# A change to a kernel

A Trainium2 kernel in raw Bass. Each change is traced through the code before it is run; then its result is given, and at the end why.

## The inputs

The reference program's inputs, by name, type and shape:

~~~text
x: float32 [128, 64, 384]
adj: float32 [128, 64, 64]
L0_gnn_W_left: float32 [2, 384, 384]
L0_gnn_W_right: float32 [2, 384, 384]
L0_gnn_W_lin: float32 [2, 384, 384]
L0_gnn_b_lin: float32 [2, 384]
L0_gnn_ln_a: float32 [2, 384]
L0_gnn_ln_b: float32 [2, 384]
L1_gnn_Wl: float32 [2, 384, 384]
L1_gnn_bl: float32 [2, 384]
L1_gnn_Ws: float32 [2, 384, 384]
L1_gnn_bs: float32 [2, 384]
L1_gnn_Wr: float32 [2, 384, 384]
L1_gnn_br: float32 [2, 384]
L1_gnn_ln_w: float32 [2, 384]
L1_gnn_ln_b: float32 [2, 384]
~~~

## The kernel

This version passes the check below. Parts that the changes do not touch are left out, as marked.

~~~python
import numpy as np
import concourse.bass as bass
from concourse import mybir
from contextlib import ExitStack
F32 = mybir.dt.float32
F32R = mybir.dt.float32r
ALU = mybir.AluOpType
ACT = mybir.ActivationFunctionType
AX = mybir.AxisListType
GRAPHS, NODES, D = 128, 64, 384
LAYERS = 2
P = 128
# ... lines 13 to 24 left out
class Plan:
    def __init__(self, body, last, head, skips):
        self.jobs, self.body, self.last = len(body), body, last
        self.ahead = body.index(head[0]) if head else len(body)
        self.behind = len(body) - self.ahead - len(head)
        assert body[self.ahead:self.ahead + len(head)] == head
# ... lines 31 to 34 left out
        for which, steps in (("body", (body, body)), ("last", (body, last))):
# ... lines 36 to 47 left out
        which = "last" if isinstance(step, int) and step == STEPS - 1 else "body"
# ... lines 49 to 86 left out
def network0(nc, core, x, x_t, adj, adj_t, w_left, w_right, w_lin_t, b_lin, ln_a, ln_b, mid, out):
# ... lines 88 to 104 left out
    with ctx:
# ... lines 106 to 123 left out
        half, mhalf = core.half, sb("mhalf", [P, GT])
# ... lines 125 to 127 left out
        scratch, scratch2 = sb("scratch", [P, 8]), sb("scratch2", [P, 4, GT])
# ... lines 129 to 252 left out
        def _(pe):
# ... lines 254 to 256 left out
            pe.wait_ge(bank_full, jobs.ahead)
# ... lines 258 to 434 left out
        def _(pool):
# ... lines 436 to 440 left out
            pool.memset(scratch2[:, :, :], 0.0).then_inc(u_added, 2)
            pool.memset(mhalf[:, :], -0.5).then_inc(made, 1)
# ... lines 443 to 450 left out
            def carry_wait(k):
                pool.tensor_tensor(scratch2[:, k, :], half[:, :], half[:, :], ALU.mult)
# ... lines 453 to 455 left out
            def masks(it, g):
# ... lines 457 to 460 left out
                carry_wait(g)
# ... lines 462 to 471 left out
            def mask_exp(it, l, g):
                n = it * INST + (l * PAIR + g)
                for k in range(2):
                    pool.wait_ge(e_done, n * 2 + (k + 1))
                    pool.tensor_tensor(E[:, 2 * k:2 * k + 2, :], E[:, 2 * k:2 * k + 2, :], AT[g][:, 2 * k:2 * k + 2, :],
                                       ALU.mult).then_inc(p_done, 1)
# ... lines 478 to 489 left out
            def final_deviation(it, g):
                pool.wait_ge(var2_ready, it * PAIR + (g + 1))
                pool.tensor_tensor(RS[g][:, :], VE[:, :], mhalf[:, :], ALU.pow).then_inc(rs_ready, 1)
# ... lines 493 to 531 left out
        def _(dve):
# ... lines 533 to 541 left out
            dve.memset(scratch[:, 0:1], 0.0).then_inc(drained, CREDIT + jobs.ahead)
# ... lines 543 to 546 left out
            dve.memset(scratch[:, 5:6], 0.0).then_inc(bank_full, jobs.ahead)
# ... lines 548 to 575 left out
            def mask_scores(it, l, g, part):
# ... lines 577 to 581 left out
                for k in part:
                    dve.wait_ge(u_full, n * 2 + (k + 1))
                    dve.tensor_tensor(UM[k][:, :, :, :].rearrange("p t s i -> p (t s i)"), ubank[k][:, :],
                                      SM[g][:, 2 * k:2 * k + 2, :, :].rearrange("p t s i -> p (t s i)"),
                                      ALU.mult).then_inc(u_masked, 1)
# ... lines 587 to 590 left out
            def statistics(now, it, l, g):
                if l == 0:
                    dve.wait_ge(stored[g], it * 16 + 16)
                for t0 in range(0, GT, 2):
# ... lines 595 to 600 left out
                    for t in pair:
                        step(dve.tensor_scalar(WS[:, t:t + 1], ps[t][:, D:D + 1], 1e-10, 1e-3, ALU.add, ALU.mult))
# ... lines 603 to 608 left out
                    for t in pair:
# ... lines 610 to 613 left out
                        dve.scalar_tensor_tensor(O[g][:, t, :], ps[t][:, 0:D], MV[:, t, 0:1], gain[l],
                                                 ALU.subtract, ALU.mult).then_inc(drained, 1)
            def factors(now, it, l, g):
                dve.wait_ge(sd_ready, it * INST + (l * PAIR + g + 1))
                own(now, step(dve.scalar_tensor_tensor(FC[:, :], SD[:, :], float(np.sqrt(D / (D - 1.0))), WS[:, :], ALU.mult, ALU.add)))
                own(now, step(dve.reciprocal(FC[:, :], FC[:, :])))
                dve.wait_ge(drained, jobs.drained(("C", l, g, GT - 1), combined(it, l, g)))
            def scale(l, g, tiles):
                s = {}
                for t in tiles:
                    ins = dve.scalar_tensor_tensor(O[g][:, t, :], O[g][:, t, :], FC[:, t:t + 1], beta[l], ALU.mult, ALU.add)
# ... lines 625 to 639 left out
            def final_statistics(now, it, g, s):
# ... lines 641 to 647 left out
                dve.tensor_scalar(scratch[:, 2 + g:3 + g], FC[:, 0:1], 0.0, None, ALU.mult)
# ... lines 649 to 652 left out
            def minus_mean(it, g):
                dve.wait_ge(rs_ready, it * PAIR + (g + 1))
                dve.scalar_tensor_tensor(NB[g][:, :], MV2[:, :, 0], -1.0, RS[g][:, :], ALU.mult, ALU.mult).then_inc(nb_ready, 1)
# ... lines 656 to 726 left out
    def first_mean(dve):
        dve.wait_ge(rs_ready, GROUPS - 1)
        dve.scalar_tensor_tensor(NB[0][:, :], MV2[:, :, 0], -1.0, RS[0][:, :], ALU.mult, ALU.mult).then_inc(nb_ready, 1)
# ... lines 730 to 732 left out
    def last_statistics(dve, pair, done):
# ... lines 734 to 737 left out
        for t in pair:
            dve.tensor_scalar(WS[:, t:t + 1], ps[t][:, D:D + 1], 1e-10, 1e-3, ALU.add, ALU.mult).then_inc(f_done, 1)
# ... lines 740 to 742 left out
        for t in pair:
# ... lines 744 to 747 left out
            dve.scalar_tensor_tensor(O[1][:, t, :], ps[t][:, 0:D], MV[:, t, 0:1], gain[LAST[0]],
                                     ALU.subtract, ALU.mult).then_inc(drained, 1)
    def last_scale(dve, done):
        dve.wait_ge(sd_ready, STEPS * INST)
        dve.wait_ge(f_done, done)
        dve.scalar_tensor_tensor(FC[:, :], SD[:, :], float(np.sqrt(D / (D - 1.0))), WS[:, :], ALU.mult, ALU.add).then_inc(f_done, 1)
# ... lines 754 to 757 left out
        for t in range(GT):
            dve.scalar_tensor_tensor(O[1][:, t, :], O[1][:, t, :], FC[:, t:t + 1], beta[LAST[0]],
                                     ALU.mult, ALU.add).then_inc(f_done, 1)
# ... lines 761 to 764 left out
def network1(nc, core, carried_over, x, b_upper, b_self, b_lower, ln_w, ln_b, out):
# ... lines 766 to 783 left out
    with ctx:
# ... lines 785 to 808 left out
        mhalf = sb("mhalf", [P, GT])
# ... lines 810 to 813 left out
        scratch, scratch2 = sb("scratch", [P, 12]), sb("scratch2", [P, 4, GT])
# ... lines 815 to 821 left out
        em_done, es_done, dg_done, p_hi, p_lo = (
            sem(n) for n in ("em_done", "es_done", "dg_done", "p_hi", "p_lo"))
# ... lines 824 to 892 left out
        def _(pe):
            pe.wait_ge(bank_full, jobs.ahead)
# ... lines 895 to 946 left out
            def body(it, first=False, last=False):
                for k in range(INST):
                    l, g = divmod(k, PAIR)
                    ahead = (it + (k == INST - 1), *following(k))
# ... lines 951 to 959 left out
                    if following(k)[0]:
                        head(*ahead)
                    project(it, l, g, 3, (LOWER, SELF))
                    if on:
                        score_parts(*ahead)
                    combine(it, l, g, range(0, 1))
                    if on:
                        scores(*ahead)
# ... lines 968 to 979 left out
        def _(act):
# ... lines 981 to 1003 left out
                for t in range(GT):
                    for q in range(2):
                        own = slice(q * NODES, (q + 1) * NODES)
                        ins = act.activation(E[own, t, :], high[own, t, own], ACT.Exp, scale=TEMPER, bias=NT[own, t:t + 1],
                                             accum_out=Z[g][own, t:t + 1])
                ins.then_inc(z_done, 1)
            def deviations(it, l, g):
                act.wait_ge(nm_ready, it * INST + (l * PAIR + g + 1))
                for t in range(GT):
                    ins = act.activation(HS[:, t, :], O[g][:, t, :], ACT.Square, bias=NM[:, t:t + 1], scale=1.0,
                                         accum_out=VS[:, t:t + 1])
                ins.then_inc(dev_done, 1)
            def last_deviations(it, l, g):
                act.wait_ge(nm_ready, it * INST + (l * PAIR + g + 1))
                for t in range(GT):
                    act.activation(HS[:, t, :], O[g][:, t, :], ACT.Square, bias=NM[:, t:t + 1], scale=1.0,
                                   accum_out=VS[:, t:t + 1]).then_inc(sq_done, 1)
            def normalise_half(i, tiles):
                act.wait_ge(nb_half, i + 1)
                for t in tiles:
                    act.activation(O[1][:, t, :], O[1][:, t, :], ACT.Identity, bias=NB[1][:, t:t + 1],
                                   scale=RS[1][:, t:t + 1]).then_inc(o_half[i], 1)
            def split_r(it, l, g, t, which=(UPPER, LOWER)):
                for m in which:
                    act.wait_ge(drained, jobs.drained(("R", l, g, (t, m)), it))
                    act.activation(HL[0][:, m, t, 0:D], HB[:, (2 * t + m) % SLOTS, :], ACT.Copy).then_inc(hl_hi, 1)
            def split_p(it, l, g):
                pl, pg = divmod((l * PAIR + g - 1) % INST, PAIR)
                act.wait_ge(em_done, it * INST + (l * PAIR + g + 2))
                act.wait_ge(bank_full, jobs.done(("C", pl, pg, GT - 1), it - (l == 0 and g == 0)))
                act.activation(PR[0][:, :, :, :], EM[:, :, :, :], ACT.Copy).then_inc(p_hi, 1)
            def normalise(it, g):
                act.wait_ge(nb_ready, it * PAIR + (g + 2))
                for t in range(GT):
                    ins = act.activation(O[g][:, t, :], O[g][:, t, :], ACT.Identity, bias=NB[g][:, t:t + 1], scale=RS[g][:, t:t + 1])
                ins.then_inc(o_out, 1)
            def body(it, first=False, last=False):
                for k in range(INST):
                    l, g = divmod(k, PAIR)
                    ahead = (it + (k == INST - 1), *following(k))
                    on = not (last and k == INST - 1)
                    split_r(it, l, g, 0)
                    split_r(it, l, g, 1)
                    if k == 0 and first:
                        split_x(0, 1, first=True)
                    split_p(it, l, g)
                    split_r(it, l, g, 2)
                    split_r(it, l, g, 3, (UPPER,))
                    if following(k)[0]:
                        split_t(*ahead)
                    split_r(it, l, g, 3, (LOWER,))
                    if on:
                        copy_hlo(*ahead)
                    if k >= PAIR and not last:
                        split_x(it + 1, k - PAIR)
                    if on:
                        exps(*ahead)
                    if on:
                        deviations(it, l, g)
                    else:
                        last_deviations(it, l, g)
                    if k == 0:
                        normalise(it - 1, 1)
                    if k == INST - 1:
                        normalise(it, 0)
            split_x(0, 0, first=True)
            first_normalise(act)
            copy_hlo(0, 0, 0)
            exps(0, 0, 0)
            body(0, first=True)
            with act.Fori(1, STEPS - 1, 1) as it:
                body(it)
            body(STEPS - 1, last=True)
            normalise_half(0, HALVES[0])
            normalise_half(1, HALVES[1][0:1])
        @block.gpsimd
        def _(pool):
            pool.memset(scratch2[:, 0, :], 0.0).then_inc(p_lo, 1)
            pool.memset(scratch2[:, 1, :], 0.0).then_inc(es_done, 1)
            pool.memset(mhalf[:, :], -0.5).then_inc(made, 1)
# ... lines 1084 to 1091 stand in the diff
                pool.wait_ge(a_in[g], (it + 1) * 16)
                for m in (UPPER, LOWER, SELF):
                    ins = pool.tensor_tensor(AM[g][:, m], A[g][:, :, 0:NODES], SIDES[:, m], ALU.mult)
                ins.then_inc(a_free[g], 1)
            def make_sides():
                whole = MS[:, :, :, :].rearrange("p s t j -> p (s t j)").rearrange("p (m j) -> p m j", j=P)
                pool.memset(whole[:, 3, :], 1.0).then_inc(made, 1)
                pool.wait_ge(made, 2)
                for m, (op, sign) in ((UPPER, (ALU.is_gt, -1)), (LOWER, (ALU.is_gt, 1)), (SELF, (ALU.is_equal, 1))):
                    pool.affine_select(out=whole[:, m:m + 1, :], in_=whole[:, 3:4, :], compare_op=op, fill=0.0, base=0,
                                       pattern=[[0, 1], [-sign, P]], channel_multiplier=sign).then_inc(made, 1)
                pool.wait_ge(made, 5)
                for q in range(2):
                    own = slice(q * NODES, (q + 1) * NODES)
                    for t in range(GT):
                        pool.tensor_tensor(SIDES[own, :, t, :], whole[own, 0:3, own], whole[own, 0:3, own], ALU.mult).then_inc(made, 1)
                pool.wait_ge(made, 5 + 2 * GT)
            def split_x(it, g):
                for c in range(KC):
                    pool.wait_ge(ht_hi, (it * INST + g) * KC + (c + 1))
                    pool.tensor_tensor(HT[g][:, 1, c, :], XT[g][:, c, :], as_f32(HT[g][:, 0, c, :]), ALU.subtract).then_inc(xt_lo, 1)
            def split_r(it, l, g, t):
                n = it * INST + (l * PAIR + g)
                for m in (UPPER, LOWER):
# ... lines 1116 to 1127 stand in the diff
                pool.wait_ge(dg_done, n + 1)
                pool.tensor_tensor(ES[:, :, :], E[:, :, :], AM[g][:, 2], ALU.mult).then_inc(es_done, 1)
            def split_p(it, l, g):
                pool.wait_ge(p_hi, it * INST + (l * PAIR + g + 1))
                pool.tensor_tensor(PR[1][:, :, :, :].rearrange("p s t i -> p (s t i)"), EM[:, :, :, :].rearrange("p s t i -> p (s t i)"),
                                   as_f32(PR[0][:, :, :, :]).rearrange("p s t i -> p (s t i)"), ALU.subtract).then_inc(p_lo, 1)
            def deviation(it, l, g):
                pool.wait_ge(var_ready, it * INST + (l * PAIR + g + 1))
                pool.tensor_tensor(FC[:, :], VV[:, :], mhalf[:, :], ALU.pow).then_inc(sd_ready, 1)
            def final_deviation(it, g):
                pool.wait_ge(var2_ready, it * PAIR + (g + 2))
                pool.tensor_tensor(RS[g][:, :], VE[:, :], mhalf[:, :], ALU.pow).then_inc(rs_ready, 1)
            def body(it, first=False, last=False):
                for k in range(INST):
                    l, g = divmod(k, PAIR)
                    ahead = (it + (k == INST - 1), *following(k))
                    on = not (last and k == INST - 1)
                    split_r(it, l, g, 0)
                    split_r(it, l, g, 1)
                    if k == 0 and first:
                        split_x(0, 1)
                    split_p(it, l, g)
                    split_r(it, l, g, 2)
                    split_r(it, l, g, 3)
                    if k >= PAIR and not last:
                        split_x(it + 1, k - PAIR)
                    if k == 0:
                        final_deviation(it - 1, 1)
                    if k == INST - 1:
                        final_deviation(it, 0)
# ... lines 1158 to 1169 stand in the diff
            body(STEPS - 1, last=True)
            for i, tiles in enumerate(HALVES):
                own = slice(tiles.start, tiles.stop)
                pool.wait_ge(ve_half, i + 1)
                pool.tensor_tensor(RS[1][:, own], VE[:, own], mhalf[:, own], ALU.pow).then_inc(rs_half, 1)
        V_RESIDUAL = 4 * GT - 1
        V_STEPS = INST * (GT + 2) + PAIR * V_RESIDUAL
        @block.vector
        def _(dve):
            dve.memset(scratch[:, 2:3], 0.0).then_inc(stored[0], 16)
            dve.memset(scratch[:, 4:5], 0.0).then_inc(dg_done, 1)
            dve.memset(scratch[:, 8:9], 0.0).then_inc(v_done, GT + 1)
            dve.memset(scratch[:, 9:10], 0.0).then_inc(bank_full, jobs.ahead)
            dve.memset(as_f32(HLO[0:NODES, :, NODES:P]), CROSS)
            dve.memset(as_f32(HLO[NODES:P, :, 0:NODES]), CROSS).then_inc(cross_made, 1)
            count = [GT + 1]
            def step(ins):
                count[0] += 1
                ins.then_inc(v_done, 1)
                return count[0]
            def own(it, k):
                dve.wait_ge(v_done, it * V_STEPS + k)
            def full(name, it):
                dve.wait_ge(bank_full, jobs.done(name, it))
                return bank[jobs.bank_of[name]]
            def turn_x(it, g, first=False):
                m = it * PAIR + g
                dve.wait_ge(xb_in, m * (XB_DMAS * 16))
                if not first:
                    dve.wait_ge(xt_lo, (m - 1) * KC)
                for c in range(KC):
                    dve.transpose(XT[g][:, c, :], XB[:, c, :]).then_inc(xt_made, 1)
            def split_t(it, l, g):
                for c in range(KC):
                    ps = full(("T", l, g, c), it)
                    dve.wait_ge(ht_hi, (it * INST + (l * PAIR + g)) * KC + (c + 1))
                    hi, lo = as_f32(HT[g][:, 0, c, :]), HT[g][:, 1, c, :]
                    dve.scalar_tensor_tensor(lo, ps[:, :], 0.0, hi, ALU.max, ALU.subtract).then_inc(drained, 1)
            def maxima(it, l, g):
                n = it * INST + (l * PAIR + g)
                dve.wait_ge(u_full, n + 1)
                dve.tensor_reduce(MX[:, :], high, AX.X, ALU.max).then_inc(mx_done, 1)
                dve.wait_ge(mx_done, n + 1)
                dve.tensor_scalar(NT[:, :], MX[:, :], -TEMPER, None, ALU.mult).then_inc(bias_ready, 1)
            def add_bias(it, l, g, t, which=(UPPER, LOWER, SELF)):
                n = it * INST + (l * PAIR + g)
                for m in which:
                    ps = full(("R", l, g, (t, m)), it)
                    if m == SELF:
                        dst = HS[:, t, :]
                    else:
                        dve.wait_ge(hl_lo, n * (2 * GT) + (2 * t + m + 1))
                        dst = HB[:, (2 * t + m) % SLOTS, :]
                    dve.tensor_tensor(dst, ps[:, 0:D], bias[:, l, m], ALU.add).then_inc(drained, 1)
            def turn_masked(it, l, g):
                n = it * INST + (l * PAIR + g)
                dve.wait_ge(p_lo, n + 1)
                dve.wait_ge(ms_done, n + 1)
                turned = EM[:, :, :, :].rearrange("p s t i -> p (s t) i")
                rows = MS[:, :, :, :].rearrange("p s t j -> p (s t) j")
                for q in range(2):
                    first, second = (slice(q * NODES + a * HALF, q * NODES + (a + 1) * HALF) for a in range(2))
                    dve.transpose(turned[first, :, first], rows[first, :, 0:HALF])
                    dve.transpose(turned[second, :, second], rows[second, :, HALF:NODES])
                    dve.transpose(turned[second, 0:GT, first], rows[first, 0:GT, HALF:NODES])
                    ins = dve.transpose(turned[first, GT:2 * GT, second], rows[second, GT:2 * GT, 0:HALF])
                ins.then_inc(em_done, 1)
            def diagonal(it, l, g):
                dve.wait_ge(es_done, it * INST + (l * PAIR + g + 2))
                dve.tensor_reduce(DG[:, :], ES[:, :, :], AX.X, ALU.add).then_inc(dg_done, 1)
            def sums(it, l, g, between=lambda t: None):
                n = it * INST + (l * PAIR + g)
                dve.wait_ge(dg_done, n + 2)
                dve.wait_ge(drained, jobs.drained(("R", l, g, (GT - 1, SELF)), it))
                if l == 0:
                    dve.wait_ge(stored[g], it * 16 + 16)
                for t in range(GT):
                    ps = full(("C", l, g, t), it)
                    step(dve.tensor_scalar(SS[:, t:t + 1], ps[:, D:D + 1], DG[:, t:t + 1], None, ALU.add))
                    dve.scalar_tensor_tensor(O[g][:, t, :], HS[:, t, :], DG[:, t:t + 1], ps[:, 0:D],
                                             ALU.mult, ALU.add, accum_out=SM[:, t:t + 1]).then_inc(drained, 1)
                    between(t)
                dve.wait_ge(drained, jobs.drained(("C", l, g, GT - 1), it))
                dve.tensor_scalar(NM[:, :], SM[:, :], -1.0 / D, None, ALU.mult).then_inc(nm_ready, 1)
                dve.wait_ge(z_done, n + 1)
                dve.scalar_tensor_tensor(DEN[:, :], Z[g][:, :], 1e-10, SS[:, :], ALU.mult, ALU.add).then_inc(den_done, 1)
                dve.wait_ge(den_done, n + 1)
                step(dve.scalar_tensor_tensor(D2[:, :], DEN[:, :], 1e-12, DEN[:, :], ALU.mult, ALU.mult))
# ... lines 1258 to 1260 left out
            def add_variance(now):
                own(now, count[0])
                dve.scalar_tensor_tensor(VV[:, :], VS[:, :], 1.0 / D, D2[:, :], ALU.mult, ALU.add).then_inc(var_ready, 1)
            def centre(l, g, tiles):
                for t in tiles:
                    ins = dve.scalar_tensor_tensor(O[g][:, t, :], O[g][:, t, :], NM[:, t:t + 1], gain[:, l, :],
                                                   ALU.add, ALU.mult)
                if GT - 1 in tiles:
                    step(ins)
            def scale(now, it, l, g, tiles):
# ... lines 1271 to 1274 left out
                for t in tiles:
                    ins = dve.scalar_tensor_tensor(O[g][:, t, :], O[g][:, t, :], FC[:, t:t + 1], beta[:, l, :], ALU.mult, ALU.add)
# ... lines 1277 to 1294 left out
                if t == GT - 1:
                    dve.wait_ge(x_free[g], it + 1 + g)
                else:
                    own(now, s[t])
                s[t] = step(dve.bn_stats(ST2[:, t, :], O[g][:, t, :]))
            def final_statistics(now, it, g, s, tiles=range(GT)):
                for t in tiles:
                    tile_statistics(now, it, g, s, t)
                own(now, s[GT - 1])
                dve.tensor_scalar(scratch[:, 10 + g:11 + g], gain[:, 0, 0:1], 0.0, None, ALU.mult)
                for t in range(GT):
                    s[t] = step(dve.bn_aggr(MV2[:, t, :], ST2[:, t, :]))
                own(now, s[GT - 1])
                dve.tensor_scalar(VE[:, :], MV2[:, :, 1], 1e-5, None, ALU.add).then_inc(var2_ready, 1)
            def minus_mean(it, g):
                dve.wait_ge(rs_ready, it * PAIR + (g + 2))
                dve.scalar_tensor_tensor(NB[g][:, :], MV2[:, :, 0], -1.0, RS[g][:, :], ALU.mult, ALU.mult).then_inc(nb_ready, 1)
            def body(it, first=False, last=False):
                if not first:
                    count[0] = 0
                for k in range(INST):
                    l, g = divmod(k, PAIR)
                    ahead = (it + (k == INST - 1), *following(k))
                    on = not (last and k == INST - 1)
                    before, pl, pg = it if k else it - 1, *divmod((k - 1) % INST, PAIR)
                    ended = {}
                    some = k or not first
                    add_bias(it, l, g, 0, (UPPER, LOWER))
                    if some:
                        variance(it, before, pl, pg)
                        centre(pl, pg, range(0, 2))
                    add_bias(it, l, g, 0, (SELF,))
                    if some:
                        centre(pl, pg, range(2, GT))
                    else:
                        turn_x(0, 1, first=True)
                    add_bias(it, l, g, 1, (UPPER,))
                    if some:
                        ended.update(scale(it, before, pl, pg, range(0, 2)))
                    add_bias(it, l, g, 1, (LOWER,))
                    if some:
                        ended.update(scale(it, before, pl, pg, range(2, GT)))
                    add_bias(it, l, g, 1, (SELF,))
                    turn_masked(it, l, g)
                    if not some:
                        ended.update(carried)
                    elif ended:
                        residual(it, before, pg, range(GT - 1), ended)
                    add_bias(it, l, g, 2)
                    diagonal(it, l, g)
                    add_bias(it, l, g, 3, (UPPER,))
                    if following(k)[0]:
                        split_t(*ahead)
                    add_bias(it, l, g, 3, (LOWER, SELF))
                    if 0 < k < INST - 1 and not last:
                        turn_x(it + 1, k - 1)
                    if not some:
                        dve.wait_ge(c_in, 16 * (5 * LAYERS - 3))
                        dve.wait_ge(core.stored[0], core.all_stored)
                    if ended:
                        if some:
                            residual(it, before, pg, range(GT - 1, GT), ended)
                        if on:
                            final_statistics(it, before, 1 - g, ended)
                    if on:
                        maxima(*ahead)
                        if ended:
                            minus_mean(before, 1 - g)
                        sums(it, l, g)
                    else:
                        sums(it, l, g, between=lambda t: tile_statistics(it, before, pg, ended, t) if t < 2 else None)
                        final_statistics(it, before, pg, ended, range(2, GT))
                assert count[0] == V_STEPS, (count[0], V_STEPS)
            first_mean(dve)
            last_statistics(dve, (0, 1), 0)
            for c in range(KC):
                dve.wait_ge(ht_hi, c + 1)
                dve.tensor_tensor(HT[0][:, 1, c, :], spare[c][:, :], as_f32(HT[0][:, 0, c, :]), ALU.subtract).then_inc(xt_lo, 1)
            last_statistics(dve, (2, 3), 6)
            dve.memset(scratch[:, 0:1], 0.0).then_inc(drained, CREDIT + jobs.ahead)
# ... lines 1375 to 1380 stand in the diff
            body(0, first=True)
            with dve.Fori(1, STEPS - 1, 1) as it:
                body(it)
            body(STEPS - 1, last=True)
            last = LAYERS - 1, 1
            for t in range(GT):
                if t == GT - 1:
                    dve.wait_ge(sq_done, GT)
                    add_variance(STEPS - 1)
                    count[0] = 0
                else:
                    dve.wait_ge(sq_done, t + 1)
                centre(*last, range(t, t + 1))
            minus_mean(STEPS - 1, 0)
            def half_chain(i, tiles, s):
                s.update(scale(STEPS, STEPS - 1, *last, tiles))
                residual(STEPS, STEPS - 1, 1, tiles, s)
                for t in tiles:
                    tile_statistics(STEPS, STEPS - 1, 1, s, t)
                own(STEPS, s[tiles[-1]])
                for t in tiles:
                    s[t] = step(dve.bn_aggr(MV2[:, t, :], ST2[:, t, :]))
                own(STEPS, s[tiles[-1]])
                dve.tensor_scalar(VE[:, tiles.start:tiles.stop], MV2[:, tiles.start:tiles.stop, 1], 1e-5, None, ALU.add).then_inc(ve_half, 1)
            def half_mean(i, tiles):
                own = slice(tiles.start, tiles.stop)
                dve.wait_ge(rs_half, i + 1)
                dve.scalar_tensor_tensor(NB[1][:, own], MV2[:, own, 0], -1.0, RS[1][:, own], ALU.mult, ALU.mult).then_inc(nb_half, 1)
            s = {}
            half_chain(0, HALVES[0], s)
            half_mean(0, HALVES[0])
            half_chain(1, HALVES[1], s)
            half_mean(1, HALVES[1])
            dve.wait_ge(nb_half, 2)
            for t in HALVES[1][1:]:
                dve.tensor_scalar(O[1][:, t, :], O[1][:, t, :], RS[1][:, t:t + 1], NB[1][:, t:t + 1],
                                  ALU.mult, ALU.add).then_inc(o_half[1], 1)
NAMES = ["x", "adj", "L0_gnn_W_left", "L0_gnn_W_right", "L0_gnn_W_lin", "L0_gnn_b_lin", "L0_gnn_ln_a", "L0_gnn_ln_b",
         "L1_gnn_Wl", "L1_gnn_bl", "L1_gnn_Ws", "L1_gnn_bs", "L1_gnn_Wr", "L1_gnn_br", "L1_gnn_ln_w", "L1_gnn_ln_b"]
QUARTERED = ["L0_gnn_W_lin", "L0_gnn_b_lin", "L0_gnn_ln_a", "L0_gnn_ln_b"]
TURNED = ["L0_gnn_W_lin", "L1_gnn_Wl", "L1_gnn_Ws", "L1_gnn_Wr"]
def program(nc, a, mid, x1, out):
    with ExitStack() as ctx:
        core = Core(nc, ctx, (a["L1_gnn_Wl"], a["L1_gnn_Wr"], a["L1_gnn_Ws"]), a["adj"])
        carried_over = network0(nc, core, a["x"], a["x_t"], a["adj"], a["adj_t"], a["L0_gnn_W_left"], a["L0_gnn_W_right"], a["L0_gnn_W_lin"],
                 a["L0_gnn_b_lin"], a["L0_gnn_ln_a"], a["L0_gnn_ln_b"], mid, x1)
        network1(nc, core, carried_over, x1, a["L1_gnn_bl"], a["L1_gnn_bs"], a["L1_gnn_br"],
                 a["L1_gnn_ln_w"], a["L1_gnn_ln_b"], out)
def kernel(**inputs):
    import concourse.bacc as bacc
    from concourse.bass_utils import run_bass_kernel_spmd as run
    nc = bacc.Bacc("TRN2", target_bir_lowering=False, num_devices=1)
    arrays, aps = {}, {}
    rows = np.asarray(inputs["x"]).reshape(GROUPS, GT * P, KC, P)
    laid = {"x": np.asarray(inputs["x"]).reshape(GRAPHS * NODES, D),
            "x_t": rows.transpose(0, 3, 2, 1),
            "adj_t": np.asarray(inputs["adj"]).transpose(0, 2, 1)}
    for name in TURNED:
        laid[name] = np.asarray(inputs[name]).transpose(0, 2, 1)
    for name in QUARTERED:
        v = np.asarray(laid[name] if name in laid else inputs[name]).copy()
        v[0] = v[0].reshape(v.shape[1:-1] + (KC, P // 32, 32)).swapaxes(-3, -2).reshape(v.shape[1:])
        laid[name] = v
    for name in NAMES + ["x_t", "adj_t"]:
        v = np.ascontiguousarray(laid[name] if name in laid else inputs[name])
        arrays["in_" + name] = v
        aps[name] = nc.dram_tensor("in_" + name, v.shape, F32, kind="ExternalInput").ap()
    x1 = nc.dram_tensor("x1", (GRAPHS * NODES, D), F32, kind="Internal").ap()
    out = nc.dram_tensor("out", (GRAPHS * NODES, D), F32, kind="ExternalOutput").ap()
    mid = nc.dram_tensor("mid", (PAIR * GT * P, D), F32, kind="Internal").ap()
    program(nc, aps, mid, x1, out)
    r = run(nc, [arrays], core_ids=[0])
    return r.results[0]["out"].reshape(GRAPHS, NODES, D)
~~~

## The check

Each version is built for the chip and then run in the instruction-level simulator with its race detector on. The run must end, and the outputs must be finite and agree with the reference within bounds. A version can fail by a data race, a semaphore race, a deadlock, NaN or inf, wrong values, a read of memory that it has not written, or a refusal by the build. The simulator fills memory that was never written with NaN and refuses most reads of bytes that still belong to an earlier tile.

## Change 1, to the kernel above

~~~diff
--- before.py
+++ after.py
@@ -1084,8 +1084,6 @@
             pool.wait_ge(made, 1)
             pool.memset(as_f32(HL[1][:, :, :, D:HLW]), 0.0)
             pool.memset(as_f32(HL[0][:, :, :, D:HLW]), 1.0).then_inc(hl_lo, SLOTS)
-            def carry_wait(k):
-                pool.tensor_tensor(scratch2[:, k, :], mhalf[:, :], mhalf[:, :], ALU.mult)
             def masks(it, g):
                 if not (isinstance(it, int) and it == 0 and g == 0):
                     pool.wait_ge(es_done, it * INST + (PAIR + g + 2 - INST))
@@ -1116,12 +1114,13 @@
                     pool.wait_ge(hl_hi, n * (2 * GT) + (2 * t + m + 1))
                     pool.tensor_tensor(HL[1][:, m, t, 0:D], HB[:, (2 * t + m) % SLOTS, :], as_f32(HL[0][:, m, t, 0:D]),
                                        ALU.subtract).then_inc(hl_lo, 1)
-            def diagonal(it, l, g):
+            def masked(it, l, g, first=False):
                 n = it * INST + (l * PAIR + g)
                 if l == 0:
                     pool.wait_ge(a_free[g], it + 1)
                 pool.wait_ge(z_done, n + 1)
-                pool.wait_ge(em_done, n + 1)
+                if not first:
+                    pool.wait_ge(em_done, n + 1)
                 for side in (UPPER, LOWER):
                     ins = pool.tensor_tensor(MS[:, side], E[:, :, :], AM[g][:, side], ALU.mult)
                 ins.then_inc(ms_done, 1)
@@ -1158,12 +1157,12 @@
                     if on and following(k)[0] == 0:
                         masks(it + (k == INST - 1), following(k)[1])
                     if on:
-                        diagonal(*ahead)
+                        masked(*ahead)
                     deviation(it, l, g)
             make_sides()
             masks(0, 0)
             last_power(pool)
-            diagonal(0, 0, 0)
+            masked(0, 0, 0, first=True)
             body(0, first=True)
             with pool.Fori(1, STEPS - 1, 1) as it:
                 body(it)
@@ -1375,6 +1374,7 @@
             maxima(0, 0, 0)
             last_scale(dve, 11)
             dve.memset(EM[:, :, :, :], 0.0).then_inc(em_done, 1)
+            dve.wait_ge(em_done, 1)
             carried = {}
             residual(0, -1, 1, range(GT), carried)
             dve.wait_ge(b_in, 16 * 3)
~~~

### Trace

1. Hunks in order.
   - Hunk 1 removes Pool's local `carry_wait(k)` in `network1`, which wrote `scratch2[:, k, :]` from `mhalf`.
   - Hunk 2 renames Pool's `diagonal` to `masked`, adds `first=False`, and skips `pool.wait_ge(em_done, n + 1)` when `first` is true. The body touches MS, ES, E, AM and the semaphores `ms_done`, `es_done`, `z_done`, `dg_done`, in layer 0 also `a_free[g]`, and when `first` is false `em_done`.
   - Hunk 3 renames the call in `body` and makes the opening call `masked(0, 0, 0, first=True)`.
   - Hunk 4 adds `dve.wait_ge(em_done, 1)` on Vector after the memset of EM.

2. Does anything still call `carry_wait` in `network1`? Pool's `masks` opens with the `es_done` wait, then waits on `a_in[g]` and writes AM; it has no call. `masked`, `split_r`, `split_x`, `split_p`, both deviations and `body` have none either. The `carry_wait(g)` in `network0` is another local definition. `scratch2` keeps its two memsets, which raise `p_lo` and `es_done` to 1. The removed helper held no wait and no increment, and nothing called it, so it was dead code.

3. Does any Pool call keep the old name? The two callers were `diagonal(*ahead)` and `diagonal(0, 0, 0)`; both are renamed. Vector's `diagonal(it, l, g)` is local to its own block and its call still resolves. `masked` differs from `masks`, so neither hides the other.

4. The removed wait at n = 0 was `em_done >= 1`, met by `dve.memset(EM...).then_inc(em_done, 1)`. What did it protect on Pool? `masked` does not touch EM; it writes MS and ES. From n = 1 the wait covers MS: `turn_masked(n - 1)` reads MS and raises `em_done` to n + 1. At n = 0 no such reader exists.

5. Earlier users of MS at n = 0 are in `make_sides`, through `whole`. With GT = 4, MS holds 2·4·64 = 512 elements, four blocks of 128, and all four are written there. The last readers are the SIDES instructions: 2·4 = 8 increments of `made`, after 5. `pool.wait_ge(made, 5 + 2 * GT)` waits for 13, so every read and write of `whole` has completed on all Pool cores before `masked` writes MS.

6. ES, E and AM at n = 0: `z_done >= 1` comes from Scalar's last exponential and covers E; `a_free[0] >= 1` covers AM[0]. `dg_done >= 1` comes from Vector's opening memset, and no earlier reader of ES is printed. The SBUF allocation lines are left out, so any overlap of ES with a `network0` buffer used by `last_scale` cannot be checked; nothing printed shows one.

7. The old wait also carried an order to Vector: memset EM → `em_done` → Pool → `ms_done` → `turn_masked(0)`, whose transposes write EM. With Pool's link gone, are the memset and the transposes unordered? The Trainium skill's Vector engine page says that the pipeline drain is not a data-visibility fence. The added `dve.wait_ge(em_done, 1)` closes this: Vector passes it only once the memset has completed, and `turn_masked(0)` comes later on the same queue.

8. Can different increments meet a wait on `em_done`? The first is the memset (value 1). The second is the last transpose of `turn_masked(0)` (value 2), issued only after Vector passed `em_done >= 1`. Scalar's `split_p(0,0,0)` waits for 2, so it reads EM after both. For the later ones, `turn_masked(n)` waits `ms_done >= n + 1`, and Pool's `masked(n)` raises that only after `em_done >= n + 1`; the increments stay in line. In the middle, at it = 5, k = 0, n = 20 (INST = 4): ahead is 21, which waits for 22, raised by `turn_masked(20)`. At the last step's last trip `on` is false, so `masked` is not called.

9. Can the new wait hang? Its only requirement is the memset directly before it on Vector; the residual that follows waits a little longer. Pool at n = 0 now needs `z_done`, which needs Scalar's exponentials and `maxima(0, 0, 0)`, issued before `last_scale`. `last_scale` needs `sd_ready`, and Pool's `last_power` still precedes `masked`. No cycle arises.

10. Does a later Pool access rely on the old wait? `deviation(0,0,0)` writes FC after `var_ready`, raised by Vector well past the memset. `split_p` reads EM after `p_hi`, which Scalar raises after `em_done >= 2`. `masked(1)` waits for 2. Each has its own later edge.

11. No certain fault stands. The riskiest new access is the transposes' write of EM after its memset, closed by `dve.wait_ge(em_done, 1)`; the earlier start of the MS write is closed by `made` at 13. The residual doubt is the unseen buffer layout. The forecast is that the version will pass.

Verdict before the run: it passes the check (chance of passing: 91 in 100).

### Result

The version passed the check. It also gave the right result on a Trainium2 chip.

## Why change 1 passed

A near version failed with a data race:

~~~text
RaceCondition: Single-core race (core 0)
WRITE(core_late) without proper synchronization with prior op WRITE(core_late) which is DVE instruction #1449, but this WRITE is only synchronized with DVE instructions through #1448.
Prior Instruction I-9207 : DVE Memset wait:S[core_n0_f_done]>=17 out=[dt.float32@core_late_set:[[1024, 128], [1, 1024]]] mode=Const constant=0  update:S[n1_em_done]++1
Current Instruction I-9235 : DVE StreamTranspose wait:S[n1_ms_done]>=1 out=[dt.float32@core_late_set:[[1024, 32], [128, 8], [1, 32]]] in=[dt.float32@n1_ms_set:[[512, 32], [64, 8], [1, 32]]] 
~~~

From that version to this one:

~~~diff
--- before.py
+++ after.py
@@ -1375,4 +1375,5 @@
             last_scale(dve, 11)
             dve.memset(EM[:, :, :, :], 0.0).then_inc(em_done, 1)
+            dve.wait_ge(em_done, 1)
             carried = {}
             residual(0, -1, 1, range(GT), carried)
~~~

`masked(0, 0, 0, first=True)` no longer waits on `em_done`. Before the change, Pool's `pool.wait_ge(em_done, n + 1)` also ordered Vector against itself: the memset of EM raised `em_done`, Pool waited for it and raised `ms_done`, and `turn_masked` waited for `ms_done` before its transposes wrote EM.

With Pool's link gone, `ms_done` says nothing about that memset. The near version lacks only `dve.wait_ge(em_done, 1)`. Its message names the pair: the DVE Memset I-9207, which updates `n1_em_done`, and the StreamTranspose I-9235, which waits `n1_ms_done >= 1`. The transpose is synchronized only through #1448, and the memset is #1449. The deciding rule is the message's: two overlapping writes on the Vector engine need proper synchronization, and issue order alone did not count. The Vector engine page of the Trainium skill agrees in kind, since its drain is not a data-visibility fence.

The added wait holds Vector until the memset has completed, and every later write of EM is issued after it. The wait sits directly behind its producer, so it cannot block on another engine.

Pool itself loses nothing. `masked` does not touch EM, and the earlier users of MS, in `make_sides`, finish under `pool.wait_ge(made, 5 + 2 * GT)`, which is 13.

The trace in hindsight. The forecast was right. Step 7 decided it: it found that Pool's wait had carried the order from Vector's memset to Vector's transposes, and named the added line that restores it. The near version's message shows exactly that pair. The recounts hold: `made` reaches 1 + 1 + 3 + 8 = 13, and `turn_masked(20)` raises `em_done` to 22. Step 6 left open whether ES overlaps a buffer of `network0`, because the allocations are left out; the simulator reported no such race on this version, and the layout itself stays unseen.

To carry over. When a wait is removed from one engine, check whether it also ordered two writes of another engine to the same buffer through a chain of semaphores, and look for a direct wait on that other engine that replaces it.
